# A change to a kernel

A Trainium2 kernel in raw Bass. Each change is traced through the code before it is run; then its result is given, and at the end why.

## The inputs

The reference program's inputs, by name, type and shape:

~~~text
L0_attn_x: float32 [8, 1024, 512]
L0_attn_time_decay: float32 [512]
L0_attn_time_first: float32 [512]
L0_attn_time_mix_k: float32 [1, 1, 512]
L0_attn_time_mix_v: float32 [1, 1, 512]
L0_attn_time_mix_r: float32 [1, 1, 512]
L0_attn_Wk: float32 [512, 512]
L0_attn_Wv: float32 [512, 512]
L0_attn_Wr: float32 [512, 512]
L0_attn_Wo: float32 [512, 512]
L0_ffn_scores: float32 [2048, 8]
L0_ffn_expert_weights: float32 [2048, 2]
L0_ffn_top_experts: int32 [2048, 2]
L0_ffn_w1: float32 [512, 4096]
L0_ffn_w2: float32 [4096, 512]
L0_c: float32 [8, 512]
L0_wmod: float32 [512, 3072]
~~~

## The kernel

This version passes the check below. Parts that the changes do not touch are left out, as marked.

~~~python
from contextlib import ExitStack
import concourse.bass as bass
from concourse import mybir
P = 128
F32 = mybir.dt.float32
F32R = mybir.dt.float32r
ALU = mybir.AluOpType
ACT = mybir.ActivationFunctionType
EPS = 1e-5
LN_EXP_SET = 6
NEG_HUGE = -1e38
GATE_FLOOR = 0.25
B, T, C = 8, 1024, 512
CT = C // P
ST = 512
TT_ = ST // P
STEPS = B * T // ST
NTOK = 2048
PIECES = NTOK // (2 * P)
FT = 4
FH = 4096
GROUPS = FH // (FT * P)
CHUNKS = NTOK // ST
TOKT = NTOK // P
MK, MV, MR, MO = range(4)
SCALE1, SHIFT1, SCALE2, SHIFT2 = range(4)
def setup(nc, io, per, scratch):
    with ExitStack() as ctx:
        def sb(name, shape, dt=F32):
            return ctx.enter_context(nc.sbuf_tensor(name, shape, dt))
        def sem(name):
            return ctx.enter_context(nc.semaphore(name))
        wraw = sb("wraw", [P, 4, CT, C])
        wmod = sb("wmod", [P, CT, 6 * C])
        c_in = sb("c_in", [B, C])
        c_exp = sb("c_exp", [B, C])
        chan_rows = sb("chan_rows", [5 * CT, P])
        c_den = sb("c_den", [B, C])
        c_rec = sb("c_rec", [B, C])
        c_silu = sb("c_silu", [B, C])
        siluT = sb("siluT", [P, CT, B])
        g_sign = sb("g_sign", [B, 2, C])
        g_neg = sb("g_neg", [B, 2, C])
        g_abs = sb("g_abs", [B, 2, C])
        g_min = sb("g_min", [B, 2, C])
        g_row = sb("g_row", [B, 2, C])
        wt_ps = ctx.enter_context(nc.psum_tensor("wt_ps", [P, 2, C], F32))
        chan_ps = ctx.enter_context(nc.psum_tensor("chan_ps", [P, C], F32))
        st_ps = ctx.enter_context(nc.psum_tensor("st_ps", [P, C], F32))
        mod_ps = ctx.enter_context(nc.psum_tensor("mod_ps", [P, 4, CT, B], F32))
        gate_ps = ctx.enter_context(nc.psum_tensor("gate_ps", [P, 2, C], F32))
        w_loaded = [sem(f"w_loaded{m}") for m in range(4)]
        wmod_loaded = sem("wmod_loaded")
        c_loaded = sem("c_loaded")
        chan_loaded = sem("chan_loaded")
        chan_in_psum = sem("chan_in_psum")
        chan_ready = sem("chan_ready")
        ident_zero = sem("ident_zero")
        ident_ready = sem("ident_ready")
        wt_in_psum = sem("wt_in_psum")
        wt_ready = sem("wt_ready")
        c_exp_ready = sem("c_exp_ready")
        silu_step = sem("silu_step")
        silu_in_psum = sem("silu_in_psum")
        siluT_ready = sem("siluT_ready")
        mod_in_psum = sem("mod_in_psum")
        gate_in_psum = sem("gate_in_psum")
        gate_step = sem("gate_step")
        gates_stored = sem("gates_stored")
        decay_ready = sem("decay_ready")
        const_ready = sem("const_ready")
        block = ctx.enter_context(nc.Block())
        @block.sync
        def _(sp):
            sp.dma_start(c_in[:], io["c"]).then_inc(c_loaded, 16)
            for m, name in enumerate(("Wk", "Wv", "Wr", "Wo")):
                sp.dma_start(wraw[:, m], io[name].rearrange("(t p) c -> p t c", p=P)).then_inc(w_loaded[m], 16)
            sp.wait_ge(gate_step, 5)
            sp.dma_start(scratch["gates"].rearrange("g b c -> b g c"), g_row[:]).then_inc(gates_stored, 16)
            sp.wait_ge(gates_stored, 16)
        @block.gpsimd
        def _(pool):
            pool.memset(per["ident"][:], 0.0).then_inc(ident_zero, 1)
            pool.memset(per["eps"][:], EPS).then_inc(const_ready, 1)
            pool.wait_ge(ident_zero, 1)
            pool.affine_select(out=per["ident"][:], in_=per["ident"][:], compare_op=ALU.not_equal, fill=1.0, base=0,
                               pattern=[[-1, P]], channel_multiplier=1).then_inc(ident_ready, 1)
        @block.scalar
        def _(act):
            act.dma_start(wmod[:], io["wmod"].rearrange("(k p) n -> p k n", p=P)).then_inc(wmod_loaded, 16)
            for i, name in enumerate(("mix_k", "mix_v", "mix_r", "decay", "first")):
                act.dma_start(chan_rows[i * CT:(i + 1) * CT, :], io[name].rearrange("(c p) -> c p", p=P)
                              ).then_inc(chan_loaded, 16)
            act.add_instruction(mybir.InstLoadActFuncSet(name=nc.get_next_instruction_name(),
                                                         act_func_set_id=LN_EXP_SET, ins=[], outs=[]))
            act.wait_ge(c_loaded, 16)
            act.activation(c_exp[:], c_in[:], ACT.Exp, scale=-1.0).then_inc(c_exp_ready, 1)
            act.wait_ge(chan_ready, 1)
            act.activation(per["neg_w"][:], per["chan"][:, 3, :], ACT.Exp).then_inc(decay_ready, 1)
            for n in range(0, 16, 2):
                act.wait_ge(wt_in_psum, n + 1)
                act.activation(per["wT"][:, n // CT, n % CT, :], wt_ps[:, n % 2, :], ACT.Copy).then_inc(wt_ready, 1)
        @block.tensor
        def _(pe):
            pe.wait_ge(ident_ready, 1)
            pe.wait_ge(chan_loaded, 80)
            nc.tensor.transpose(chan_ps[:, 0:5 * CT], chan_rows[:], per["ident"][0:5 * CT, 0:5 * CT]
                                ).then_inc(chan_in_psum, 1)
            pe.wait_ge(silu_step, 3)
            for k in range(CT):
                last = nc.tensor.transpose(st_ps[:, k * B:(k + 1) * B], c_silu[:, k * P:(k + 1) * P],
                                           per["ident"][0:B, 0:B])
            last.then_inc(silu_in_psum, 1)
            n = 0
            for m in range(4):
                pe.wait_ge(w_loaded[m], 16)
                for c in range(CT):
                    if n >= 2:
                        pe.wait_ge(wt_ready if n % 2 == 0 else per["wt_ready_v"], (n - 2) // 2 + 1)
                    for t in range(CT):
                        last = nc.tensor.transpose(wt_ps[:, n % 2, t * P:(t + 1) * P],
                                                   wraw[:, m, t, c * P:(c + 1) * P], per["ident"][:])
                    last.then_inc(wt_in_psum, 1)
                    n += 1
            pe.wait_ge(wmod_loaded, 16)
            pe.wait_ge(siluT_ready, 1)
            for q, col in ((SCALE1, 1), (SHIFT1, 0), (SCALE2, 4), (SHIFT2, 3)):
                for c in range(CT):
                    for k in range(CT):
                        last = nc.tensor.matmul(mod_ps[:, q, c, :],
                                                wmod[:, k, col * C + c * P:col * C + (c + 1) * P],
                                                siluT[:, k, :], start=(k == 0), stop=(k == CT - 1))
            last.then_inc(mod_in_psum, 1)
            for g, col in ((0, 2), (1, 5)):
                for k in range(CT):
                    last = nc.tensor.matmul(gate_ps[0:B, g, :], siluT[:, k, :], wmod[:, k, col * C:(col + 1) * C],
                                            start=(k == 0), stop=(k == CT - 1))
            last.then_inc(gate_in_psum, 1)
        @block.vector
        def _(dve):
            dve.wait_ge(c_exp_ready, 1)
            nc.vector.tensor_scalar(c_den[:], c_exp[:], 1.0, None, ALU.add).then_inc(silu_step, 1)
            dve.wait_ge(silu_step, 1)
            nc.vector.reciprocal(c_rec[:], c_den[:]).then_inc(silu_step, 1)
            dve.wait_ge(silu_step, 2)
            nc.vector.tensor_tensor(c_silu[:], c_in[:], c_rec[:], ALU.mult).then_inc(silu_step, 1)
            dve.wait_ge(silu_in_psum, 1)
            nc.vector.tensor_copy(siluT[:], st_ps[:, 0:CT * B].rearrange("p (k b) -> p k b", b=B)
                                  ).then_inc(siluT_ready, 1)
            dve.wait_ge(chan_in_psum, 1)
            nc.vector.tensor_copy(per["chan"][:], chan_ps[:, 0:5 * CT].rearrange("p (i c) -> p i c", c=CT)
                                  ).then_inc(chan_ready, 1)
            dve.wait_ge(chan_ready, 1)
            nc.vector.tensor_scalar(per["one_less_mix"][:], per["chan"][:, 0:3, :], -1.0, 1.0, ALU.mult, ALU.add
                                    ).then_inc(const_ready, 1)
            nc.vector.tensor_scalar(per["neg_u"][:], per["chan"][:, 4, :], -1.0, None, ALU.mult
                                    ).then_inc(const_ready, 1)
            dve.wait_ge(decay_ready, 1)
            nc.vector.tensor_scalar(per["w"][:], per["neg_w"][:], -1.0, None, ALU.mult).then_inc(const_ready, 1)
            for n in range(1, 16, 2):
                dve.wait_ge(wt_in_psum, n + 1)
                nc.vector.tensor_copy(per["wT"][:, n // CT, n % CT, :], wt_ps[:, n % 2, :]
                                      ).then_inc(per["wt_ready_v"], 1)
            dve.wait_ge(mod_in_psum, 1)
            for q in range(4):
                nc.vector.tensor_scalar(per["modT"][:, :, q, :].rearrange("p b c -> p c b"), mod_ps[:, q, :, :],
                                        1.0 if q in (SCALE1, SCALE2) else 0.0, None, ALU.add).then_inc(const_ready, 1)
            dve.wait_ge(gate_in_psum, 1)
            gate = gate_ps[0:B, :, :]
            nc.vector.tensor_scalar(g_sign[:], gate, 0.0, 2.0, ALU.is_ge, ALU.mult).then_inc(gate_step, 1)
            nc.vector.tensor_scalar(g_neg[:], gate, -1.0, None, ALU.mult).then_inc(gate_step, 1)
            dve.wait_ge(gate_step, 2)
            nc.vector.tensor_tensor(g_abs[:], gate, g_neg[:], ALU.max).then_inc(gate_step, 1)
            dve.wait_ge(gate_step, 3)
            nc.vector.tensor_scalar(g_min[:], g_abs[:], GATE_FLOOR, None, ALU.max).then_inc(gate_step, 1)
            dve.wait_ge(gate_step, 4)
            nc.vector.scalar_tensor_tensor(out=g_row[:], in0=g_sign[:], scalar=1.0, in1=g_min[:],
                                           op0=ALU.subtract, op1=ALU.mult).then_inc(gate_step, 1)
def attention(nc, io, per, scratch, out):
    with ExitStack() as ctx:
        def sb(name, shape, dt=F32):
            return ctx.enter_context(nc.sbuf_tensor(name, shape, dt))
        def sem(name):
            return ctx.enter_context(nc.semaphore(name))
        xin = sb("xin", [P, 2, TT_, C])
        xres = sb("xres", [P, TT_, C])
        gate = sb("gate", [P, C])
# ... lines 188 to 192 left out
        mod = sb("mod", [P, 4, CT])
        hT = sb("hT", [P, CT, ST + 1])
        mix = sb("mix", [P, 2, 3, CT, ST])
        state = sb("state", [P, 2, 3, 2, ST + 1])
        kb = sb("kb", [P, 2, 2, ST])
        vb = sb("vb", [P, 2, 2, ST])
        mb = sb("mb", [P, 2, 2, ST])
        eb = sb("eb", [P, 2, 2, ST])
        kp = sb("kp", [P, 2, ST])
        ha = sb("ha", [P, 2, ST])
        e1 = sb("e1", [P, 2, ST])
        ga = sb("ga", [P, 2, ST])
        gb = sb("gb", [P, 2, ST])
        yT = sb("yT", [P, 2, CT, ST])
        proj = [ctx.enter_context(nc.psum_tensor(f"proj{m}", [P, 2, ST], F32)) for m in range(3)]
        misc = ctx.enter_context(nc.psum_tensor("misc", [P, 2, ST], F32))
        x_loaded = [sem("x_loaded0"), sem("x_loaded1")]
# ... lines 210 to 221 left out
        hT_ready = sem("hT_ready")
# ... lines 223 to 259 left out
        block = ctx.enter_context(nc.Block())
        def over_batches(eng, batch):
            batch(0, first=True, last=False)
            with eng.Fori(1, B - 1) as b:
                batch(b, first=False, last=False)
            batch(B - 1, first=False, last=True)
        @block.sync
        def _(sp):
            def load_x(b, h):
                s = b * 2 + h
                sp.dma_start(xin[:, h], x_rows[bass.ds(s, 1)].rearrange("o p t c -> (o p) t c")
                             ).then_inc(x_loaded[h], 16)
            def residual(b, h, step, wait_stored):
                if wait_stored:
                    sp.wait_ge(out_stored, step * 16)
                sp.dma_start(xres[:], x_rows[bass.ds(step, 1)].rearrange("o p t c -> (o p) t c")
                             ).then_inc(xres_loaded, 16)
                if h == 0:
                    if wait_stored:
                        sp.wait_ge(gated_ready, step * 4)
                    sp.dma_start(gate[:], scratch["gates"][0, bass.ds(b, 1), :].to_broadcast([P, C])
                                 ).then_inc(gate_loaded, 16)
                sp.wait_ge(res_ready, step * 4 + 4)
                sp.dma_start(out_rows[bass.ds(step, 1)].rearrange("o p t c -> (o p) t c"), xres[:]
                             ).then_inc(out_stored, 16)
            load_x(0, 0)
            load_x(0, 1)
            def batch(b, first, last):
                for h in range(2):
                    s = b * 2 + h
                    if not last:
                        sp.wait_ge(xnT_in_psum, s * 4 + 4)
                        load_x(b + 1, h)
                    if not (first and h == 0):
                        if h == 0:
                            residual(b - 1, 1, s - 1, True)
                        else:
                            residual(b, 0, s - 1, not first)
            over_batches(sp, batch)
            residual(B - 1, 1, STEPS - 1, True)
            sp.wait_ge(out_stored, STEPS * 16)
        @block.scalar
        def _(act):
            def rstd_of(s):
                act.wait_ge(mv_ready, s * 4 + 4)
                nc.scalar.activation(lnv[:], mv[:, :, 1], ACT.Ln, bias=per["eps"][:, 0:1]).then_inc(lnv_ready, 1)
                act.wait_ge(lnv_ready, s + 1)
                nc.scalar.activation(rstd[:], lnv[:], ACT.Exp, scale=-0.5).then_inc(rstd_ready, 1)
            def normalise(s, h):
                act.wait_ge(nmr_ready, s + 1)
                for t in range(TT_):
                    nc.scalar.activation(xin[:, h, t], xin[:, h, t], ACT.Identity, bias=nmr[:, t:t + 1],
                                         scale=rstd[:, t:t + 1]).then_inc(xn_ready, 1)
            def modulate(s, h, b, first_step):
                act.wait_ge(mod_ready, b + 1)
                act.wait_ge(shift_ready, s + 1)
                if not first_step:
                    act.wait_ge(mix_ready, s * 12)
                for c in range(CT):
                    act.wait_ge(xnT_in_psum, s * 4 + c + 1)
                    nc.scalar.activation(hT[:, c, 1:ST + 1], misc[:, c % 2], ACT.Identity,
                                         bias=mod[:, SHIFT1, c:c + 1], scale=mod[:, SCALE1, c:c + 1]
                                         ).then_inc(hT_ready, 1)
            def mixprods(s, h, m, wait_free):
                if wait_free:
                    act.wait_ge(in_psum[m], s * 2 - 2)
                for c in range(CT):
                    if m == 0:
                        act.wait_ge(hT_ready, s * 4 + c + 1)
                    nc.scalar.activation(mix[:, h, m, c], hT[:, c, 1:ST + 1], ACT.Copy,
                                         scale=per["chan"][:, m, c:c + 1]).then_inc(mixprod_ready, 1)
            def evacuate_kv(u, q, m, old):
                act.wait_ge(in_psum[m], u + 1)
                if old:
                    if m == 0:
                        act.wait_ge(kp_ready, u - 1)
                    else:
                        act.wait_ge(n2_ready, u - 1)
                nc.scalar.activation((kb if m == 0 else vb)[:, q], proj[m][:], ACT.Copy
                                     ).then_inc(k_ready if m == 0 else v_ready, 1)
# ... lines 340 to 372 left out
            def inverse(u):
                act.wait_ge(logm_ready, u + 1)
                nc.scalar.activation(ga[:], ga[:], ACT.Exp, scale=-1.0).then_inc(inv_ready, 1)
            rstd_of(0)
            normalise(0, 0)
            modulate(0, 0, 0, True)
            for m in range(3):
                mixprods(0, 0, m, False)
            rstd_of(1)
            normalise(1, 1)
            for m in range(2):
                evacuate_kv(0, 0, m, False)
            evacuate_r(0, 0, False)
            def batch(b, first, last):
                for h in range(2):
                    s = b * 2 + h
                    u = b * 4 + 2 * h
                    ahead = not (last and h == 1)
                    nb = b + h
                    behind = not (first and h == 0)
                    exponentials(u, 0)
                    if not last:
                        rstd_of(s + 2)
                    if ahead:
                        modulate(s + 1, 1 - h, nb, False)
                        mixprods(s + 1, 1 - h, 0, behind)
                    evacuate_kv(u + 1, 1, 0, behind)
                    evacuate_kv(u + 1, 1, 1, behind)
                    log_den(u)
                    if ahead:
                        mixprods(s + 1, 1 - h, 1, behind)
                    inverse(u)
                    if ahead:
                        mixprods(s + 1, 1 - h, 2, behind)
                    evacuate_r(u + 1, 1, behind)
                    if not last:
                        normalise(s + 2, h)
                    exponentials(u + 1, 1)
                    if ahead:
                        evacuate_kv(u + 2, 0, 0, True)
                        evacuate_kv(u + 2, 0, 1, True)
                    log_den(u + 1)
                    inverse(u + 1)
                    if ahead:
                        evacuate_r(u + 2, 0, True)
            over_batches(act, batch)
        @block.tensor
        def _(pe):
            def transposes(s, h, cs, old):
                pe.wait_ge(xn_ready, s * 4 + 4)
                for c in cs:
                    if c >= 2:
                        pe.wait_ge(hT_ready, s * 4 + c - 1)
                    elif old:
                        pe.wait_ge(res_ready, s * 4 - 9 + c)
                    for t in range(TT_):
                        last = nc.tensor.transpose(misc[:, c % 2, t * P:(t + 1) * P], xin[:, h, t, c * P:(c + 1) * P],
                                                   per["ident"][:])
                    last.then_inc(xnT_in_psum, 1)
            def project(s, h, p, u, ms, old):
                for m in ms:
                    pe.wait_ge(mix_ready, s * 12 + 4 * m + 4)
                    if old:
                        pe.wait_ge((k_ready, v_ready, absr_ready)[m], u)
                    for i in range(2):
                        d = 2 * p + i
                        for c in range(CT):
                            last = nc.tensor.matmul(proj[m][:, i], per["wT"][:, m, c, d * P:(d + 1) * P],
                                                    mix[:, h, m, c], start=(c == 0), stop=(c == CT - 1))
                    last.then_inc(in_psum[m], 1)
            def out_project(s, h, ahead):
                pe.wait_ge(y_ready, s * 2 + 2)
                for t in range(TT_):
                    if t >= 2:
                        pe.wait_ge(res_ready, s * 4 + t - 1)
                    elif ahead:
                        pe.wait_ge(hT_ready, s * 4 + 8 + t + 3)
                    else:
                        pe.wait_ge(res_ready, s * 4 - 1 + t)
                    for c in range(CT):
                        last = nc.tensor.matmul(misc[:, t % 2], yT[:, h, c, t * P:(t + 1) * P], per["wT"][:, MO, c, :],
                                                start=(c == 0), stop=(c == CT - 1))
                    last.then_inc(o_in_psum, 1)
            transposes(0, 0, range(CT), False)
            project(0, 0, 0, 0, range(3), False)
            def batch(b, first, last):
                for h in range(2):
                    s = b * 2 + h
                    u = b * 4 + 2 * h
                    ahead = not (last and h == 1)
                    if ahead:
                        if first:
                            pe.wait_ge(hT_ready, s * 4 + 4)
                        transposes(s + 1, 1 - h, range(0, 2), not first)
                    project(s, h, 1, u + 1, range(0, 1), True)
                    if ahead:
                        transposes(s + 1, 1 - h, range(2, 4), not first)
                    project(s, h, 1, u + 1, range(1, 3), True)
                    if not (first and h == 0):
                        out_project(s - 1, 1 - h, ahead)
                    if ahead:
                        project(s + 1, 1 - h, 0, u + 2, range(3), True)
            over_batches(pe, batch)
            out_project(STEPS - 1, 1, False)
        @block.vector
        def _(dve):
            def stats(s, h, x_count, old):
                dve.wait_ge(x_loaded[h], x_count)
                if old:
                    dve.wait_ge(xn_ready, s * 4)
                for t in range(TT_):
                    nc.vector.bn_stats(bn6[:, t], xin[:, h, t]).then_inc(bn_ready, 1)
            def aggregate():
                for t in range(TT_):
                    nc.vector.bn_aggr(mv[:, t], bn6[:, t]).then_inc(mv_ready, 1)
            def neg_mean_rstd(s):
                dve.wait_ge(mv_ready, s * 4 + 4)
                dve.wait_ge(rstd_ready, s + 1)
                nc.vector.scalar_tensor_tensor(out=nmr[:], in0=mv[:, :, 0], scalar=-1.0, in1=rstd[:],
                                               op0=ALU.mult, op1=ALU.mult).then_inc(nmr_ready, 1)
            def shift(s, h, first_step, stats_after):
                if not first_step:
                    dve.wait_ge(mix_ready, s * 12)
                if stats_after is not None:
                    dve.wait_ge(bn_ready, stats_after * 4 + 4)
                if h == 0:
                    nc.vector.memset(hT[:, :, 0], 0.0).then_inc(shift_ready, 1)
                else:
                    dve.wait_ge(hT_ready, s * 4)
                    nc.vector.tensor_copy(hT[:, :, 0], hT[:, :, ST]).then_inc(shift_ready, 1)
            def batch_mod(b, wait_free):
                if wait_free:
                    dve.wait_ge(hT_ready, b * 8)
                nc.vector.tensor_copy(mod[:], per["modT"][:, bass.ds(b, 1), :, :].rearrange("p o q c -> p (o q) c")
                                      ).then_inc(mod_ready, 1)
            def add_shifted(s, h, m):
                for c in range(CT):
                    if m == 0 and c == 0:
                        dve.wait_ge(shift_ready, s + 1)
                    dve.wait_ge(mixprod_ready, s * 12 + 4 * m + c + 1)
                    nc.vector.scalar_tensor_tensor(out=mix[:, h, m, c], in0=hT[:, c, 0:ST],
                                                   scalar=per["one_less_mix"][:, m, c:c + 1], in1=mix[:, h, m, c],
                                                   op0=ALU.mult, op1=ALU.add).then_inc(mix_ready, 1)
# ... lines 516 to 571 left out
            def residual(step, b, ts):
                for t in ts:
                    if t == 0:
                        dve.wait_ge(gate_loaded, b * 16 + 16)
                    dve.wait_ge(o_in_psum, step * 4 + t + 1)
                    nc.vector.tensor_tensor(misc[:, t % 2], misc[:, t % 2], gate[:], ALU.mult).then_inc(gated_ready, 1)
                    dve.wait_ge(gated_ready, step * 4 + t + 1)
                    dve.wait_ge(xres_loaded, step * 16 + 16)
                    nc.vector.tensor_tensor(xres[:, t], misc[:, t % 2], xres[:, t], ALU.add).then_inc(res_ready, 1)
            batch_mod(0, False)
            stats(0, 0, 16, False)
# ... lines 583 to 585 left out
            stats(1, 1, 16, True)
            dve.wait_ge(bn_ready, 8)
            aggregate()
            for m in range(3):
                add_shifted(0, 0, m)
            neg_mean_rstd(1)
            running_max(0, 0, 0, 0)
            def batch(b, first, last):
# ... lines 594 to 631 left out
def ffn(nc, io, per, out):
    with ExitStack() as ctx:
        def sb(name, shape, dt=F32):
            return ctx.enter_context(nc.sbuf_tensor(name, shape, dt))
        def sem(name):
            return ctx.enter_context(nc.semaphore(name))
# ... lines 638 to 643 left out
        wraw = sb("ffn_wraw", [P, CT, C])
# ... lines 645 to 655 left out
        gate = h_raw
        up = ctx.enter_context(nc.psum_tensor("up", [P, FT, ST], F32))
        down = ctx.enter_context(nc.psum_tensor("down", [P, TT_, C], F32))
# ... lines 659 to 690 left out
        block = ctx.enter_context(nc.Block())
        JOBS = 2 * CHUNKS
        TURNS = GROUPS // 2
# ... lines 694 to 785 left out
        def _(pool):
            for c in range(CHUNKS):
                pool.wait_ge(xnT_in_psum, 4 * c + 4)
                pool.memset(y[:, 4 * c:4 * c + 4], 0.0).then_inc(zero_ready, 1)
# ... lines 790 to 903 left out
def adaln_rwkv_ffn(nc, io, out):
    with ExitStack() as ctx:
        def sb(name, shape, dt=F32):
            return ctx.enter_context(nc.sbuf_tensor(name, shape, dt))
        scratch = {"gates": nc.dram_tensor("gates", (2, B, C), F32, kind="Internal").ap()}
        per = {
            "ident": sb("ident", [P, P]),
            "eps": sb("eps", [P, 1]),
            "chan": sb("chan", [P, 5, CT]),
            "one_less_mix": sb("one_less_mix", [P, 3, CT]),
            "neg_w": sb("neg_w", [P, CT]),
            "w": sb("w", [P, CT]),
            "neg_u": sb("neg_u", [P, CT]),
            "modT": sb("modT", [P, B, 4, CT]),
            "gates": scratch["gates"],
            "wt_ready_v": ctx.enter_context(nc.semaphore("wt_ready_v")),
        }
        with ExitStack() as attention_only:
            per["wT"] = attention_only.enter_context(nc.sbuf_tensor("wT", [P, 4, CT, C], F32))
            setup(nc, io, per, scratch)
            attention(nc, io, per, scratch, out)
        ffn(nc, io, per, out)
_INS = {
# ... lines 927 to 931 left out
def kernel(**inputs):
# ... lines 933 to 936 left out
    nc = _bacc.Bacc("TRN2", target_bir_lowering=False, num_devices=1)
    arrays, io = {}, {}
    for name, short in _INS.items():
# ... lines 940 to 945 left out
        io[short] = nc.dram_tensor(f"in_{short}", a.shape, _mybir.dt.from_np(a.dtype), kind="ExternalInput").ap()
    out = nc.dram_tensor("out_0", (B * T, C), _mybir.dt.float32, kind="ExternalOutput").ap()
# ... lines 948 to 951 left out
~~~

## The check

Each version is built for the chip and then run in the instruction-level simulator with its race detector on. The run must end, and the outputs must be finite and agree with the reference within bounds. A version can fail by a data race, a semaphore race, a deadlock, NaN or inf, wrong values, a read of memory that it has not written, or a refusal by the build. The simulator fills memory that was never written with NaN and refuses most reads of bytes that still belong to an earlier tile. The race detector takes semaphore waits and drains, with what follows from them, as order. Queue order serves between TensorE's matmuls and transposes, except in the row-tile case below; on another engine it does not order a compute instruction's write after an earlier compute instruction's read, whatever the distance. It also counts as data races, when nothing orders them, two engines on one PSUM bank and 32-partition quadrant, reads included; two matmuls from different row tiles of one tiling mode into one bank and quadrant; and two Pool instructions in which different Q7 cores both read or both write the same 16 partitions, the cores being counted from each operand's start partition. A wait on an engine's compute instruction covers its earlier compute instructions. Most reads of SBUF or PSUM bytes last written under another tensor's name are refused, padding included.

## Change 1, to the kernel above

~~~diff
--- before.py
+++ after.py
@@ -24,158 +24,6 @@
 TOKT = NTOK // P
 MK, MV, MR, MO = range(4)
 SCALE1, SHIFT1, SCALE2, SHIFT2 = range(4)
-def setup(nc, io, per, scratch):
-    with ExitStack() as ctx:
-        def sb(name, shape, dt=F32):
-            return ctx.enter_context(nc.sbuf_tensor(name, shape, dt))
-        def sem(name):
-            return ctx.enter_context(nc.semaphore(name))
-        wraw = sb("wraw", [P, 4, CT, C])
-        wmod = sb("wmod", [P, CT, 6 * C])
-        c_in = sb("c_in", [B, C])
-        c_exp = sb("c_exp", [B, C])
-        chan_rows = sb("chan_rows", [5 * CT, P])
-        c_den = sb("c_den", [B, C])
-        c_rec = sb("c_rec", [B, C])
-        c_silu = sb("c_silu", [B, C])
-        siluT = sb("siluT", [P, CT, B])
-        g_sign = sb("g_sign", [B, 2, C])
-        g_neg = sb("g_neg", [B, 2, C])
-        g_abs = sb("g_abs", [B, 2, C])
-        g_min = sb("g_min", [B, 2, C])
-        g_row = sb("g_row", [B, 2, C])
-        wt_ps = ctx.enter_context(nc.psum_tensor("wt_ps", [P, 2, C], F32))
-        chan_ps = ctx.enter_context(nc.psum_tensor("chan_ps", [P, C], F32))
-        st_ps = ctx.enter_context(nc.psum_tensor("st_ps", [P, C], F32))
-        mod_ps = ctx.enter_context(nc.psum_tensor("mod_ps", [P, 4, CT, B], F32))
-        gate_ps = ctx.enter_context(nc.psum_tensor("gate_ps", [P, 2, C], F32))
-        w_loaded = [sem(f"w_loaded{m}") for m in range(4)]
-        wmod_loaded = sem("wmod_loaded")
-        c_loaded = sem("c_loaded")
-        chan_loaded = sem("chan_loaded")
-        chan_in_psum = sem("chan_in_psum")
-        chan_ready = sem("chan_ready")
-        ident_zero = sem("ident_zero")
-        ident_ready = sem("ident_ready")
-        wt_in_psum = sem("wt_in_psum")
-        wt_ready = sem("wt_ready")
-        c_exp_ready = sem("c_exp_ready")
-        silu_step = sem("silu_step")
-        silu_in_psum = sem("silu_in_psum")
-        siluT_ready = sem("siluT_ready")
-        mod_in_psum = sem("mod_in_psum")
-        gate_in_psum = sem("gate_in_psum")
-        gate_step = sem("gate_step")
-        gates_stored = sem("gates_stored")
-        decay_ready = sem("decay_ready")
-        const_ready = sem("const_ready")
-        block = ctx.enter_context(nc.Block())
-        @block.sync
-        def _(sp):
-            sp.dma_start(c_in[:], io["c"]).then_inc(c_loaded, 16)
-            for m, name in enumerate(("Wk", "Wv", "Wr", "Wo")):
-                sp.dma_start(wraw[:, m], io[name].rearrange("(t p) c -> p t c", p=P)).then_inc(w_loaded[m], 16)
-            sp.wait_ge(gate_step, 5)
-            sp.dma_start(scratch["gates"].rearrange("g b c -> b g c"), g_row[:]).then_inc(gates_stored, 16)
-            sp.wait_ge(gates_stored, 16)
-        @block.gpsimd
-        def _(pool):
-            pool.memset(per["ident"][:], 0.0).then_inc(ident_zero, 1)
-            pool.memset(per["eps"][:], EPS).then_inc(const_ready, 1)
-            pool.wait_ge(ident_zero, 1)
-            pool.affine_select(out=per["ident"][:], in_=per["ident"][:], compare_op=ALU.not_equal, fill=1.0, base=0,
-                               pattern=[[-1, P]], channel_multiplier=1).then_inc(ident_ready, 1)
-        @block.scalar
-        def _(act):
-            act.dma_start(wmod[:], io["wmod"].rearrange("(k p) n -> p k n", p=P)).then_inc(wmod_loaded, 16)
-            for i, name in enumerate(("mix_k", "mix_v", "mix_r", "decay", "first")):
-                act.dma_start(chan_rows[i * CT:(i + 1) * CT, :], io[name].rearrange("(c p) -> c p", p=P)
-                              ).then_inc(chan_loaded, 16)
-            act.add_instruction(mybir.InstLoadActFuncSet(name=nc.get_next_instruction_name(),
-                                                         act_func_set_id=LN_EXP_SET, ins=[], outs=[]))
-            act.wait_ge(c_loaded, 16)
-            act.activation(c_exp[:], c_in[:], ACT.Exp, scale=-1.0).then_inc(c_exp_ready, 1)
-            act.wait_ge(chan_ready, 1)
-            act.activation(per["neg_w"][:], per["chan"][:, 3, :], ACT.Exp).then_inc(decay_ready, 1)
-            for n in range(0, 16, 2):
-                act.wait_ge(wt_in_psum, n + 1)
-                act.activation(per["wT"][:, n // CT, n % CT, :], wt_ps[:, n % 2, :], ACT.Copy).then_inc(wt_ready, 1)
-        @block.tensor
-        def _(pe):
-            pe.wait_ge(ident_ready, 1)
-            pe.wait_ge(chan_loaded, 80)
-            nc.tensor.transpose(chan_ps[:, 0:5 * CT], chan_rows[:], per["ident"][0:5 * CT, 0:5 * CT]
-                                ).then_inc(chan_in_psum, 1)
-            pe.wait_ge(silu_step, 3)
-            for k in range(CT):
-                last = nc.tensor.transpose(st_ps[:, k * B:(k + 1) * B], c_silu[:, k * P:(k + 1) * P],
-                                           per["ident"][0:B, 0:B])
-            last.then_inc(silu_in_psum, 1)
-            n = 0
-            for m in range(4):
-                pe.wait_ge(w_loaded[m], 16)
-                for c in range(CT):
-                    if n >= 2:
-                        pe.wait_ge(wt_ready if n % 2 == 0 else per["wt_ready_v"], (n - 2) // 2 + 1)
-                    for t in range(CT):
-                        last = nc.tensor.transpose(wt_ps[:, n % 2, t * P:(t + 1) * P],
-                                                   wraw[:, m, t, c * P:(c + 1) * P], per["ident"][:])
-                    last.then_inc(wt_in_psum, 1)
-                    n += 1
-            pe.wait_ge(wmod_loaded, 16)
-            pe.wait_ge(siluT_ready, 1)
-            for q, col in ((SCALE1, 1), (SHIFT1, 0), (SCALE2, 4), (SHIFT2, 3)):
-                for c in range(CT):
-                    for k in range(CT):
-                        last = nc.tensor.matmul(mod_ps[:, q, c, :],
-                                                wmod[:, k, col * C + c * P:col * C + (c + 1) * P],
-                                                siluT[:, k, :], start=(k == 0), stop=(k == CT - 1))
-            last.then_inc(mod_in_psum, 1)
-            for g, col in ((0, 2), (1, 5)):
-                for k in range(CT):
-                    last = nc.tensor.matmul(gate_ps[0:B, g, :], siluT[:, k, :], wmod[:, k, col * C:(col + 1) * C],
-                                            start=(k == 0), stop=(k == CT - 1))
-            last.then_inc(gate_in_psum, 1)
-        @block.vector
-        def _(dve):
-            dve.wait_ge(c_exp_ready, 1)
-            nc.vector.tensor_scalar(c_den[:], c_exp[:], 1.0, None, ALU.add).then_inc(silu_step, 1)
-            dve.wait_ge(silu_step, 1)
-            nc.vector.reciprocal(c_rec[:], c_den[:]).then_inc(silu_step, 1)
-            dve.wait_ge(silu_step, 2)
-            nc.vector.tensor_tensor(c_silu[:], c_in[:], c_rec[:], ALU.mult).then_inc(silu_step, 1)
-            dve.wait_ge(silu_in_psum, 1)
-            nc.vector.tensor_copy(siluT[:], st_ps[:, 0:CT * B].rearrange("p (k b) -> p k b", b=B)
-                                  ).then_inc(siluT_ready, 1)
-            dve.wait_ge(chan_in_psum, 1)
-            nc.vector.tensor_copy(per["chan"][:], chan_ps[:, 0:5 * CT].rearrange("p (i c) -> p i c", c=CT)
-                                  ).then_inc(chan_ready, 1)
-            dve.wait_ge(chan_ready, 1)
-            nc.vector.tensor_scalar(per["one_less_mix"][:], per["chan"][:, 0:3, :], -1.0, 1.0, ALU.mult, ALU.add
-                                    ).then_inc(const_ready, 1)
-            nc.vector.tensor_scalar(per["neg_u"][:], per["chan"][:, 4, :], -1.0, None, ALU.mult
-                                    ).then_inc(const_ready, 1)
-            dve.wait_ge(decay_ready, 1)
-            nc.vector.tensor_scalar(per["w"][:], per["neg_w"][:], -1.0, None, ALU.mult).then_inc(const_ready, 1)
-            for n in range(1, 16, 2):
-                dve.wait_ge(wt_in_psum, n + 1)
-                nc.vector.tensor_copy(per["wT"][:, n // CT, n % CT, :], wt_ps[:, n % 2, :]
-                                      ).then_inc(per["wt_ready_v"], 1)
-            dve.wait_ge(mod_in_psum, 1)
-            for q in range(4):
-                nc.vector.tensor_scalar(per["modT"][:, :, q, :].rearrange("p b c -> p c b"), mod_ps[:, q, :, :],
-                                        1.0 if q in (SCALE1, SCALE2) else 0.0, None, ALU.add).then_inc(const_ready, 1)
-            dve.wait_ge(gate_in_psum, 1)
-            gate = gate_ps[0:B, :, :]
-            nc.vector.tensor_scalar(g_sign[:], gate, 0.0, 2.0, ALU.is_ge, ALU.mult).then_inc(gate_step, 1)
-            nc.vector.tensor_scalar(g_neg[:], gate, -1.0, None, ALU.mult).then_inc(gate_step, 1)
-            dve.wait_ge(gate_step, 2)
-            nc.vector.tensor_tensor(g_abs[:], gate, g_neg[:], ALU.max).then_inc(gate_step, 1)
-            dve.wait_ge(gate_step, 3)
-            nc.vector.tensor_scalar(g_min[:], g_abs[:], GATE_FLOOR, None, ALU.max).then_inc(gate_step, 1)
-            dve.wait_ge(gate_step, 4)
-            nc.vector.scalar_tensor_tensor(out=g_row[:], in0=g_sign[:], scalar=1.0, in1=g_min[:],
-                                           op0=ALU.subtract, op1=ALU.mult).then_inc(gate_step, 1)
 def attention(nc, io, per, scratch, out):
     with ExitStack() as ctx:
         def sb(name, shape, dt=F32):
@@ -190,7 +38,7 @@
         lnv = sb("lnv", [P, TT_])
         rstd = sb("rstd", [P, TT_])
         nmr = sb("nmr", [P, TT_])
-        mod = sb("mod", [P, 4, CT])
+        mod = sb("mod", [P, 2, CT])
         hT = sb("hT", [P, CT, ST + 1])
         mix = sb("mix", [P, 2, 3, CT, ST])
         state = sb("state", [P, 2, 3, 2, ST + 1])
@@ -206,6 +54,54 @@
         yT = sb("yT", [P, 2, CT, ST])
         proj = [ctx.enter_context(nc.psum_tensor(f"proj{m}", [P, 2, ST], F32)) for m in range(3)]
         misc = ctx.enter_context(nc.psum_tensor("misc", [P, 2, ST], F32))
+        c_in = gate[0:B, :]
+        chan_rows = e1[0:5 * CT, 0, 0:P]
+        w_raw = [t[:].rearrange("p a b c -> p (a b) c") for t in (kb, vb, mb, eb)]
+        spare = mix[:, 1].rearrange("p m c t -> p (m c t)")
+        wmod1 = spare[:, 0:2 * CT * C].rearrange("p (k n) -> p k n", k=CT)
+        wmod_ga = spare[:, 2 * CT * C:3 * CT * C].rearrange("p (k n) -> p k n", k=CT)
+        wmod2 = yT[:].rearrange("p h c t -> p (h c t)").rearrange("p (k n) -> p k n", k=CT)
+        wmod_gb = xres
+        gate_rows = xres[0:B, 0:2, :]
+        siluT = sb("siluT", [P, CT, B])
+        silu_exp = sb("silu_exp", [P, CT, B])
+        silu_den = sb("silu_den", [P, CT, B])
+        silu_rec = sb("silu_rec", [P, CT, B])
+        g_work = sb("g_work", [P, 6, 2, CT, B])
+        chan_ps = misc[:, 0, 0:5 * CT]
+        cT_ps = misc[:, 1, 0:CT * B].rearrange("p (k b) -> p k b", k=CT)
+        mod1_ps = proj[1][:, 1, 0:2 * CT * B].rearrange("p (q c b) -> p q c b", q=2, c=CT)
+        mod2_ps = misc[:, 0, 0:2 * CT * B].rearrange("p (q c b) -> p q c b", q=2, c=CT)
+        gT_ps = misc[:, 0, 64:64 + 2 * CT * B].rearrange("p (g c b) -> p g c b", g=2, c=CT)
+        c_loaded = sem("c_loaded")
+        chan_loaded = sem("chan_loaded")
+        w_loaded = [sem(f"w_loaded{m}") for m in range(4)]
+        wmod1_loaded = sem("wmod1_loaded")
+        wmod_ga_loaded = sem("wmod_ga_loaded")
+        wmod2_loaded = sem("wmod2_loaded")
+        wmod_gb_loaded = sem("wmod_gb_loaded")
+        ident_zero = sem("ident_zero")
+        ident_ready = sem("ident_ready")
+        eps_ready = sem("eps_ready")
+        chan_in_psum = sem("chan_in_psum")
+        chan_ready = sem("chan_ready")
+        const_ready = sem("const_ready")
+        decay_ready = sem("decay_ready")
+        cT_in_psum = sem("cT_in_psum")
+        c_exp_ready = sem("c_exp_ready")
+        silu_step = sem("silu_step")
+        mod1_in_psum = sem("mod1_in_psum")
+        mod1_ready = sem("mod1_ready")
+        mod2_in_psum = sem("mod2_in_psum")
+        g_floor = sem("g_floor")
+        g_step = sem("g_step")
+        mod2_ready = sem("mod2_ready")
+        gate_rows_in_psum = sem("gate_rows_in_psum")
+        gate_rows_ready = sem("gate_rows_ready")
+        gates_stored = sem("gates_stored")
+        wt_in_psum = sem("wt_in_psum")
+        wt_even = sem("wt_even")
+        wt_odd = sem("wt_odd")
         x_loaded = [sem("x_loaded0"), sem("x_loaded1")]
         xres_loaded = sem("xres_loaded")
         gate_loaded = sem("gate_loaded")
@@ -282,8 +178,22 @@
                 sp.wait_ge(res_ready, step * 4 + 4)
                 sp.dma_start(out_rows[bass.ds(step, 1)].rearrange("o p t c -> (o p) t c"), xres[:]
                              ).then_inc(out_stored, 16)
+            sp.dma_start(c_in, io["c"]).then_inc(c_loaded, 16)
+            for i, name in enumerate(("mix_k", "mix_v", "mix_r", "decay", "first")):
+                sp.dma_start(chan_rows[i * CT:(i + 1) * CT, :], io[name].rearrange("(c p) -> c p", p=P)
+                             ).then_inc(chan_loaded, 16)
             load_x(0, 0)
+            wmod_rows = io["wmod"].rearrange("(k p) n -> p k n", p=P)
+            sp.dma_start(wmod1, wmod_rows[:, :, 0:2 * C]).then_inc(wmod1_loaded, 16)
+            for m, name in enumerate(("Wk", "Wv", "Wr", "Wo")):
+                sp.dma_start(w_raw[m], io[name].rearrange("(t p) c -> p t c", p=P)).then_inc(w_loaded[m], 16)
             load_x(0, 1)
+            sp.dma_start(wmod_ga, wmod_rows[:, :, 2 * C:3 * C]).then_inc(wmod_ga_loaded, 16)
+            sp.dma_start(wmod2, wmod_rows[:, :, 3 * C:5 * C]).then_inc(wmod2_loaded, 16)
+            sp.dma_start(wmod_gb[:], wmod_rows[:, :, 5 * C:6 * C]).then_inc(wmod_gb_loaded, 16)
+            sp.wait_ge(gate_rows_ready, 2)
+            sp.dma_start(scratch["gates"].rearrange("g b c -> b g c"), gate_rows).then_inc(gates_stored, 16)
+            sp.wait_ge(gates_stored, 16)
             def batch(b, first, last):
                 for h in range(2):
                     s = b * 2 + h
@@ -298,8 +208,19 @@
             over_batches(sp, batch)
             residual(B - 1, 1, STEPS - 1, True)
             sp.wait_ge(out_stored, STEPS * 16)
+        @block.gpsimd
+        def _(pool):
+            pool.memset(per["ident"][:], 0.0).then_inc(ident_zero, 1)
+            pool.memset(per["eps"][:], EPS).then_inc(eps_ready, 1)
+            pool.wait_ge(ident_zero, 1)
+            pool.affine_select(out=per["ident"][:], in_=per["ident"][:], compare_op=ALU.not_equal, fill=1.0, base=0,
+                               pattern=[[-1, P]], channel_multiplier=1).then_inc(ident_ready, 1)
         @block.scalar
         def _(act):
+            def transposed_weights(m):
+                for c in range(0, CT, 2):
+                    act.wait_ge(wt_in_psum, 4 * m + c + 1)
+                    nc.scalar.activation(per["wT"][:, m, c, :], proj[2][:, 0], ACT.Copy).then_inc(wt_even, 1)
             def rstd_of(s):
                 act.wait_ge(mv_ready, s * 4 + 4)
                 nc.scalar.activation(lnv[:], mv[:, :, 1], ACT.Ln, bias=per["eps"][:, 0:1]).then_inc(lnv_ready, 1)
@@ -373,15 +294,27 @@
             def inverse(u):
                 act.wait_ge(logm_ready, u + 1)
                 nc.scalar.activation(ga[:], ga[:], ACT.Exp, scale=-1.0).then_inc(inv_ready, 1)
+            act.add_instruction(mybir.InstLoadActFuncSet(name=nc.get_next_instruction_name(),
+                                                         act_func_set_id=LN_EXP_SET, ins=[], outs=[]))
+            act.wait_ge(cT_in_psum, 1)
+            nc.scalar.activation(silu_exp[:], cT_ps, ACT.Exp, scale=-1.0).then_inc(c_exp_ready, 1)
+            act.wait_ge(chan_ready, 1)
+            nc.scalar.activation(per["neg_w"][:], per["chan"][:, 3, :], ACT.Exp).then_inc(decay_ready, 1)
+            act.wait_ge(eps_ready, 1)
             rstd_of(0)
             normalise(0, 0)
             modulate(0, 0, 0, True)
-            for m in range(3):
-                mixprods(0, 0, m, False)
+            mixprods(0, 0, 0, False)
+            transposed_weights(0)
+            transposed_weights(1)
+            mixprods(0, 0, 1, False)
+            transposed_weights(2)
+            mixprods(0, 0, 2, False)
+            transposed_weights(3)
+            for m in range(2):
+                evacuate_kv(0, 0, m, False)
             rstd_of(1)
             normalise(1, 1)
-            for m in range(2):
-                evacuate_kv(0, 0, m, False)
             evacuate_r(0, 0, False)
             def batch(b, first, last):
                 for h in range(2):
@@ -395,6 +328,8 @@
                         rstd_of(s + 2)
                     if ahead:
                         modulate(s + 1, 1 - h, nb, False)
+                        if not behind:
+                            act.wait_ge(mod2_in_psum, 1)
                         mixprods(s + 1, 1 - h, 0, behind)
                     evacuate_kv(u + 1, 1, 0, behind)
                     evacuate_kv(u + 1, 1, 1, behind)
@@ -453,8 +388,62 @@
                         last = nc.tensor.matmul(misc[:, t % 2], yT[:, h, c, t * P:(t + 1) * P], per["wT"][:, MO, c, :],
                                                 start=(c == 0), stop=(c == CT - 1))
                     last.then_inc(o_in_psum, 1)
+            def transpose_weights(m):
+                pe.wait_ge(w_loaded[m], 16)
+                for c in range(CT):
+                    if m or c >= 2:
+                        pe.wait_ge((wt_even, wt_odd)[c % 2], 2 * m + c // 2)
+                    for t in range(CT):
+                        last = nc.tensor.transpose(proj[2][:, c % 2, t * P:(t + 1) * P],
+                                                   w_raw[m][:, t, c * P:(c + 1) * P], per["ident"][:])
+                    last.then_inc(wt_in_psum, 1)
+            def modulation(dest, w, col):
+                for c in range(CT):
+                    for k in range(CT):
+                        last = nc.tensor.matmul(dest[:, c, :], w[:, k, col * C + c * P:col * C + (c + 1) * P],
+                                                siluT[:, k, :], start=(k == 0), stop=(k == CT - 1))
+                return last
+            pe.wait_ge(ident_ready, 1)
+            pe.wait_ge(chan_loaded, 80)
+            nc.tensor.transpose(chan_ps, chan_rows, per["ident"][0:5 * CT, 0:5 * CT]).then_inc(chan_in_psum, 1)
+            pe.wait_ge(c_loaded, 16)
+            for k in range(CT):
+                last = nc.tensor.transpose(cT_ps[:, k, :], c_in[:, k * P:(k + 1) * P], per["ident"][0:B, 0:B])
+            last.then_inc(cT_in_psum, 1)
+            pe.wait_ge(silu_step, 3)
+            pe.wait_ge(wmod1_loaded, 16)
+            modulation(mod1_ps[:, SCALE1], wmod1, 1)
+            modulation(mod1_ps[:, SHIFT1], wmod1, 0).then_inc(mod1_in_psum, 1)
+            pe.wait_ge(chan_ready, 1)
             transposes(0, 0, range(CT), False)
-            project(0, 0, 0, 0, range(3), False)
+            transpose_weights(MK)
+            transpose_weights(MV)
+            pe.wait_ge(wt_even, 2)
+            pe.wait_ge(wt_odd, 2)
+            project(0, 0, 0, 0, range(0, 1), False)
+            transpose_weights(MR)
+            pe.wait_ge(mod1_ready, 2)
+            project(0, 0, 0, 0, range(1, 2), False)
+            transpose_weights(MO)
+            pe.wait_ge(wt_even, 8)
+            pe.wait_ge(wt_odd, 8)
+            project(0, 0, 0, 0, range(2, 3), False)
+            pe.wait_ge(hT_ready, 4)
+            pe.wait_ge(wmod_ga_loaded, 16)
+            modulation(gT_ps[:, 0], wmod_ga, 0)
+            pe.wait_ge(wmod2_loaded, 16)
+            modulation(mod2_ps[:, SCALE2 - 2], wmod2, 1)
+            modulation(mod2_ps[:, SHIFT2 - 2], wmod2, 0)
+            pe.wait_ge(wmod_gb_loaded, 16)
+            modulation(gT_ps[:, 1], wmod_gb, 0).then_inc(mod2_in_psum, 1)
+            pe.wait_ge(g_step, 5)
+            pe.wait_ge(mod2_ready, 2)
+            for g in range(2):
+                for c in range(CT):
+                    last = nc.tensor.transpose(misc[0:B, 1 - g, c * P:(c + 1) * P], g_work[:, 5, g, c, :],
+                                               per["ident"][:])
+            last.then_inc(gate_rows_in_psum, 1)
+            pe.wait_ge(gate_rows_ready, 2)
             def batch(b, first, last):
                 for h in range(2):
                     s = b * 2 + h
@@ -464,10 +453,10 @@
                         if first:
                             pe.wait_ge(hT_ready, s * 4 + 4)
                         transposes(s + 1, 1 - h, range(0, 2), not first)
-                    project(s, h, 1, u + 1, range(0, 1), True)
+                    project(s, h, 1, u + 1, range(0, 2), True)
                     if ahead:
                         transposes(s + 1, 1 - h, range(2, 4), not first)
-                    project(s, h, 1, u + 1, range(1, 3), True)
+                    project(s, h, 1, u + 1, range(2, 3), True)
                     if not (first and h == 0):
                         out_project(s - 1, 1 - h, ahead)
                     if ahead:
@@ -503,7 +492,7 @@
             def batch_mod(b, wait_free):
                 if wait_free:
                     dve.wait_ge(hT_ready, b * 8)
-                nc.vector.tensor_copy(mod[:], per["modT"][:, bass.ds(b, 1), :, :].rearrange("p o q c -> p (o q) c")
+                nc.vector.tensor_copy(mod[:], per["modT"][:, bass.ds(b, 1), 0:2, :].rearrange("p o q c -> p (o q) c")
                                       ).then_inc(mod_ready, 1)
             def add_shifted(s, h, m):
                 for c in range(CT):
@@ -578,18 +567,67 @@
                     dve.wait_ge(gated_ready, step * 4 + t + 1)
                     dve.wait_ge(xres_loaded, step * 16 + 16)
                     nc.vector.tensor_tensor(xres[:, t], misc[:, t % 2], xres[:, t], ALU.add).then_inc(res_ready, 1)
-            batch_mod(0, False)
+            def transposed_weights(m):
+                for c in range(1, CT, 2):
+                    dve.wait_ge(wt_in_psum, 4 * m + c + 1)
+                    nc.vector.tensor_copy(per["wT"][:, m, c, :], proj[2][:, 1]).then_inc(wt_odd, 1)
+            def modulation_rows(ps, first_row, done):
+                for q in range(2):
+                    nc.vector.tensor_scalar(per["modT"][:, :, first_row + q, :].rearrange("p b c -> p c b"), ps[:, q],
+                                            1.0 - q, None, ALU.add).then_inc(done, 1)
+            dve.wait_ge(chan_in_psum, 1)
+            nc.vector.tensor_copy(per["chan"][:].rearrange("p i c -> p (i c)"), chan_ps).then_inc(chan_ready, 1)
+            dve.wait_ge(c_exp_ready, 1)
+            nc.vector.tensor_scalar(silu_den[:], silu_exp[:], 1.0, None, ALU.add).then_inc(silu_step, 1)
+            dve.wait_ge(silu_step, 1)
+            nc.vector.reciprocal(silu_rec[:], silu_den[:]).then_inc(silu_step, 1)
+            dve.wait_ge(silu_step, 2)
+            nc.vector.tensor_tensor(siluT[:], cT_ps, silu_rec[:], ALU.mult).then_inc(silu_step, 1)
+            dve.wait_ge(chan_ready, 1)
+            nc.vector.tensor_scalar(per["one_less_mix"][:], per["chan"][:, 0:3, :], -1.0, 1.0, ALU.mult, ALU.add
+                                    ).then_inc(const_ready, 1)
+            nc.vector.tensor_scalar(per["neg_u"][:], per["chan"][:, 4, :], -1.0, None, ALU.mult
+                                    ).then_inc(const_ready, 1)
+            dve.wait_ge(decay_ready, 1)
+            nc.vector.tensor_scalar(per["w"][:], per["neg_w"][:], -1.0, None, ALU.mult).then_inc(const_ready, 1)
             stats(0, 0, 16, False)
             shift(0, 0, True, 0)
             aggregate()
             neg_mean_rstd(0)
+            dve.wait_ge(mod1_in_psum, 1)
+            modulation_rows(mod1_ps, SCALE1, mod1_ready)
+            dve.wait_ge(mod1_ready, 2)
+            batch_mod(0, False)
+            dve.wait_ge(const_ready, 3)
+            add_shifted(0, 0, 0)
+            transposed_weights(0)
+            transposed_weights(1)
+            add_shifted(0, 0, 1)
+            transposed_weights(2)
+            add_shifted(0, 0, 2)
+            transposed_weights(3)
             stats(1, 1, 16, True)
             dve.wait_ge(bn_ready, 8)
             aggregate()
-            for m in range(3):
-                add_shifted(0, 0, m)
             neg_mean_rstd(1)
             running_max(0, 0, 0, 0)
+            dve.wait_ge(mod2_in_psum, 1)
+            g = [g_work[:, i] for i in range(6)]
+            modulation_rows(mod2_ps, SCALE2, mod2_ready)
+            nc.vector.tensor_copy(g[0], gT_ps).then_inc(g_step, 1)
+            dve.wait_ge(g_step, 1)
+            nc.vector.tensor_scalar(g[1], g[0], -1.0, None, ALU.mult).then_inc(g_step, 1)
+            nc.vector.tensor_scalar(g[2], g[0], 0.0, 2.0, ALU.is_ge, ALU.mult).then_inc(g_step, 1)
+            dve.wait_ge(g_step, 3)
+            nc.vector.tensor_tensor(g[3], g[0], g[1], ALU.max).then_inc(g_step, 1)
+            dve.wait_ge(g_step, 4)
+            nc.vector.tensor_scalar(g[4], g[3], GATE_FLOOR, None, ALU.max).then_inc(g_floor, 1)
+            dve.wait_ge(g_floor, 1)
+            nc.vector.scalar_tensor_tensor(out=g[5], in0=g[2], scalar=1.0, in1=g[4], op0=ALU.subtract, op1=ALU.mult
+                                           ).then_inc(g_step, 1)
+            dve.wait_ge(gate_rows_in_psum, 1)
+            for i in range(2):
+                nc.vector.tensor_copy(gate_rows[:, i], misc[0:B, 1 - i, :]).then_inc(gate_rows_ready, 1)
             def batch(b, first, last):
                 for h in range(2):
                     s = b * 2 + h
@@ -916,11 +954,9 @@
             "neg_u": sb("neg_u", [P, CT]),
             "modT": sb("modT", [P, B, 4, CT]),
             "gates": scratch["gates"],
-            "wt_ready_v": ctx.enter_context(nc.semaphore("wt_ready_v")),
         }
         with ExitStack() as attention_only:
             per["wT"] = attention_only.enter_context(nc.sbuf_tensor("wT", [P, 4, CT, C], F32))
-            setup(nc, io, per, scratch)
             attention(nc, io, per, scratch, out)
         ffn(nc, io, per, out)
 _INS = {
@@ -934,7 +970,7 @@
     import concourse.bacc as _bacc
     from concourse import mybir as _mybir
     from concourse.bass_utils import run_bass_kernel_spmd as _run
-    nc = _bacc.Bacc("TRN2", target_bir_lowering=False, num_devices=1)
+    nc = _bacc.Bacc("TRN2", target_bir_lowering=False, num_devices=1, dynamic_dma_scratch_size=1024)
     arrays, io = {}, {}
     for name, short in _INS.items():
         a = _np.ascontiguousarray(inputs[name])
~~~

### Trace

1. The diff, hunk by hunk.
   - `setup` is deleted, with its block, its PSUM tensors and its semaphores.
   - `mod` shrinks to `[P, 2, CT]`.
   - New views reuse `gate`, `e1`, `kb/vb/mb/eb`, `mix[:, 1]`, `yT`, `xres`, `misc`, `proj[1][:, 1]` and `proj[2]`. There are five new small tensors and about 32 semaphores.
   - SP gains the parameter loads and the gates store. Pool builds `ident` and `eps` inside the attention block.
   - ACT gains the table load, silu exp, `neg_w`, the even weight copies, and a wait on `mod2_in_psum` in the first trip.
   - PE gains transposes, modulations and gate rows; `batch` now projects m=0,1 before transposes 2..3.
   - DVE gains constants, modulation rows, odd copies and the gate chain; `batch_mod` reads rows 0:2.
   - `wt_ready_v` goes, and the DMA scratch becomes 1024.

2. Does it fit? In bytes per partition: xin 16384, xres 8192, gate 2048, hT 8208, mix 49152, state 24624, kb..eb 32768, kp/ha/e1/ga/gb 20480, yT 16384, wT 32768. That is 211008. The `per` constants add 1204, small statistics and `mod` about 208, and the new tensors 4·128 + 1536 = 2048, giving about 214468. The Trainium skill's SBUF page gives 224 KiB active less a 16 KiB descriptor scratch, about 208 KiB, which this exceeds by about 1,600 bytes. The scratch setting is now 1024. Read as bytes per partition, the limit is about 223 KiB and the sum fits. Pool's printed code issues no DMA. PSUM is 3·2 + 2 = 8 banks, exactly full.

3. Are the view shapes right? `mix[:, 1]` has 6144 elements: `wmod1` takes 0..4095 and `wmod_ga` 4096..6143. `yT` has 4096, equal to CT·2C. `xres` is `[P,4,512]`, equal to `wmod_gb`. `kb` merges to `[P,4,512]`. In `misc` bank 0, `mod2_ps` holds columns 0..63 and `gT_ps` 64..127. All views keep their tensor's own name, so no foreign-name read arises.

4. Start of the chain. PE waits `chan_loaded` 80, all five DMAs in full, then transposes into bank 0. After `c_loaded` 16 it writes bank 1 and increments `cT_in_psum`. ACT reads bank 1; DVE reads it only after `c_exp_ready`, so the two reads are ordered. DVE's bank 0 copy meets no other engine there. PE's next writes to `misc` come after `silu_step` 3 and `wait_ge(chan_ready, 1)`, which cover both banks.

5. Does any DVE or ACT step read its own fresh result? `silu_step` 1 and 2 separate the silu steps, `chan_ready` precedes `one_less_mix`, and `decay_ready` precedes `w`. `const_ready` 3 precedes `add_shifted`, counting one_less_mix, neg_u and w. ACT's later use of `neg_w` is covered through DVE's `decay_ready` wait and then ACT's `mod_ready` wait. `eps_ready` covers the Ln bias.

6. Modulation 1. `wmod1` column block 1 is the scale and 0 the shift. The rows get `1.0 - q`: 1.0 to row 0, 0.0 to row 1. `batch_mod(0)` waits `mod1_ready` 2, and SCALE1=0, SHIFT1=1 index the two-row `mod`. The source regroups `(o q)` with o of count 1 and a stride unequal to 2 rows. A size-1 dimension has no second address; the data are right, though the builder's acceptance is not printed. PE overwrites `proj[1]` only after `mod1_ready` 2.

7. Weight ring by hand. m=0: c=0,1 are free; c=2 waits `wt_even` 1, c=3 `wt_odd` 1. m=1: c=0 waits even 2, c=2 even 3. m=3: c=2 waits even 7, c=3 odd 7. ACT waits `wt_in_psum` 1,3,5..15, DVE 2,4..16. Each wait names the last reader of that bank. Project m=0 has even/odd 2. Project m=1 follows MR's waits for 4 and 4, so MV is complete. Project m=2 into `proj[2]` follows 8 and 8.

8. Can the interleaving deadlock? ACT runs mixprods 0, copies 0 and 1, mixprods 1, copies 2, mixprods 2, copies 3. DVE runs add_shifted and copies in the same order. PE needs `mix_ready` 4 after MV, 8 after MR, 12 after MO; each arrives before the next copies that its owner makes. Then ACT's `evacuate_kv` needs `in_psum[0]` and `[1]`, already issued by PE. `rstd_of(1)` needs `mv_ready` 8, which DVE gives after `xn_ready` 4 only. `neg_mean_rstd(1)` gets `rstd_ready` 2. The body of `running_max` is left out, but the k and v evacuations precede the gate work on ACT. No cycle among the printed waits.

9. Are the raw weights overwritten early? `kb` and `vb` are written after ACT saw `wt_in_psum` 15. DVE saw 16 before any `mb` use. For `eb`, ACT's `evacuate_r` wait on `in_psum[2]` follows all transposes on PE if its left-out body keeps the usual wait; k/v evacuation alone leaves count 15, the whole of Wo except c=3. DVE's later increments also cover 16: `nmr_ready` 2, waited in `normalise(1, 1)`, follows DVE's wait of 16. Closed without the unseen body.

10. Statistics moved behind the copies: does `aggregate` overwrite `mv` still being read? DVE's own read in `neg_mean_rstd(0)` leads through `nmr_ready`, ACT's normalise and `xn_ready` 4, waited in `stats(1, 1, ...)`. ACT's Ln read is covered by `rstd_ready` 1. Both sides hold.

11. Gate path. PE waits `hT_ready` 4, so ACT has read all of `misc`, then writes bank 0. The groups run one after another; the PSUM page says a first matmul clears bits, not data, so finished groups survive. `g_step` counts copy 1, negate and sign 3, max 4, final 5; `g_floor` orders g[4]. PE waits `g_step` 5 and `mod2_ready` 2 before the transposes, `[128,8]` to `[8,128]` with the full identity. g=0 goes to bank 1 and g=1 to bank 0; DVE reads `1 - i`, matching. The `xres` rows are written after PE finished `wmod_gb`.

12. Reuse afterwards. SP waits `gate_rows_ready` 2 and `gates_stored` 16 before loading `xres` or `gate`. The gates DRAM write is therefore landed before its reads. ACT waits `mod2_in_psum` before writing `mix[:, 1]`; DVE waits it before `yT`. PE waits `gate_rows_ready` 2 before `transposes(1, 1, ...)`.

13. Moved m=1 projection in `batch`. It waits `mix_ready` s·12+8 and `v_ready` u+1. For u=0 this is `evacuate_kv(0, 0, 1)`, before ACT's batch; for middle and last trips it is `evacuate_kv(u + 2, 0, 1)` of the previous half. ACT's `modulate` is not needed first, so no new cycle.

14. Removed waits: the ffn reads `modT`, `eps`, `ident` and gates after the attention block ends, and rows 2..3 are written in it. Ffn lines are partly left out. The riskiest new access is ACT's write of `mix[:, 1]` over `wmod_ga`, closed by `act.wait_ge(mod2_in_psum, 1)`. The remaining doubts are the scratch setting and the size-1 regroup at build. The forecast is a pass.

Verdict before the run: it passes the check (chance of passing: 84 in 100).

### Result

The version passed the check.

## Why change 1 passed

A near version read memory that it had not written, or went out of bounds:

~~~text
RuntimeError: Attempt to read data for sbuf tensor modT (id: 13) accessed memory that's partially uninitialized
~~~

From that version to this one:

~~~diff
--- before.py
+++ after.py
@@ -39,5 +39,5 @@
         rstd = sb("rstd", [P, TT_])
         nmr = sb("nmr", [P, TT_])
-        mod = sb("mod", [P, 4, CT])
+        mod = sb("mod", [P, 2, CT])
         hT = sb("hT", [P, CT, ST + 1])
         mix = sb("mix", [P, 2, 3, CT, ST])
@@ -493,5 +493,5 @@
                 if wait_free:
                     dve.wait_ge(hT_ready, b * 8)
-                nc.vector.tensor_copy(mod[:], per["modT"][:, bass.ds(b, 1), :, :].rearrange("p o q c -> p (o q) c")
+                nc.vector.tensor_copy(mod[:], per["modT"][:, bass.ds(b, 1), 0:2, :].rearrange("p o q c -> p (o q) c")
                                       ).then_inc(mod_ready, 1)
             def add_shifted(s, h, m):
~~~

The easiest place to break is `batch_mod(0, False)`. Before the change, `setup` filled all four rows of `per["modT"]` in its own block, so a four-row copy in attention was safe.

Now `modulation_rows(mod1_ps, SCALE1, mod1_ready)` writes rows 0 and 1, and `dve.wait_ge(mod1_ready, 2)` covers those two only. Rows 2 and 3 come from `modulation_rows(mod2_ps, SCALE2, mod2_ready)`. That stands later in the same DVE stream, after `dve.wait_ge(mod2_in_psum, 1)`.

The near version still copied `per["modT"][:, bass.ds(b, 1), :, :]` at that early point, half of it unwritten. The message says so: reading `modT` "accessed memory that's partially uninitialized". The `0:2` in the passing version limits the read to the finished rows, and `mod = sb("mod", [P, 2, CT])` matches it. The printed attention code uses only `SCALE1` and `SHIFT1` of `mod`, indices 0 and 1, so nothing is lost.

The rule is the check's: a version can fail by a read of memory that it has not written. Which rows are written by then comes from the code. What the near version would do on a chip was not run.

The trace in hindsight. The forecast was right. Step 6 decided the `modT` read: two rows written, `mod1_ready` 2 awaited, a two-row `mod` indexed by 0 and 1. It did not say that a four-row read would meet rows 2 and 3 unwritten; step 14 noted only that they are written within the block.

Step 8 is incomplete in "which DVE gives after `xn_ready` 4 only", and false if that is read as the sole condition: `stats(1, 1, 16, True)` also waits for `x_loaded[1]` at 16, `dve.wait_ge(bn_ready, 8)` follows, and the odd copies precede both. No cycle results.

The pass settles step 2's doubt about `dynamic_dma_scratch_size=1024` for the build, and step 6's about the `(o q)` regroup. Step 2 guessed the unit of the scratch size. Steps 8 and 9 touched left-out bodies.

To carry over. When a preparation phase is merged into the main block and a table is filled in two parts, compare the rows each early reader takes with the rows whose writes its wait covers, and check that the reader needs no others.
